# Rework of the GpSimd layer-norm tail into tensor_tensor steps, and adjacency masking moved one piece ahead on VectorE

A Trainium2 kernel in raw Bass, reviewed for correctness before it was run.

## The reference

~~~python
import numpy as np
import jax
import jax.numpy as jnp
def _softmax(x, axis=-1):
    return jax.nn.softmax(x, axis=axis)
def _gelu(x):
    return jax.nn.gelu(x, approximate=True)
def _silu(x):
    return jax.nn.silu(x)
def _sigmoid(x):
    return jax.nn.sigmoid(x)
def _layernorm(x, axis=-1, eps=1e-05):
    m = jnp.mean(x, axis=axis, keepdims=True)
    v = jnp.var(x, axis=axis, keepdims=True)
    return (x - m) / jnp.sqrt(v + eps)
def _scatter_add(tgt, idx, src, axis=0):
    return tgt.at[idx].add(src)
def _segment_sum(src, seg, n):
    return jax.ops.segment_sum(src, seg, n)
kernel_name = 'mk_adj_resnorm_d1_adj_r2_4f5836'
def setup_inputs(seed: int=0):
    np.random.seed(seed)
    _w = jnp.asarray
    def _rec_inputs():
        import jax
        import jax.numpy as jnp
        _gk = jax.random.key(seed)
        x = -0.0005207 + 1.001 * jax.random.normal(jax.random.fold_in(_gk, 1), (4096, 128), jnp.float32)
        _a = jax.random.bernoulli(jax.random.fold_in(_gk, 2), 0.000976562, (4096, 4096))
        _a = jnp.logical_or(_a, jnp.swapaxes(_a, -1, -2))
        _a = jnp.logical_or(_a, jnp.eye(4096, dtype=bool))
        adj = _a.astype(jnp.int32)
        return (x, adj)
    x, adj = _rec_inputs()
    def _L0_gnn_setup():
        import math
        import jax, jax.numpy as jnp
        import numpy as np
        N = 4096
        F_IN = 128
        F_OUT = 128
        key = jax.random.key(seed)
        ks = jax.random.split(key, 9)
        s = 1.0 / math.sqrt(F_IN)
        return {'x': jax.random.normal(ks[0], (N, F_IN), dtype=jnp.float32), 'adj': jax.random.randint(ks[1], (N, N), 0, 2, dtype=jnp.int32), 'Wq': jax.random.uniform(ks[2], (F_OUT, F_IN), jnp.float32, -s, s), 'bq': jax.random.uniform(ks[3], (F_OUT,), jnp.float32, -s, s), 'Wk': jax.random.uniform(ks[4], (F_OUT, F_IN), jnp.float32, -s, s), 'bk': jax.random.uniform(ks[5], (F_OUT,), jnp.float32, -s, s), 'Wv': jax.random.uniform(ks[6], (F_OUT, F_IN), jnp.float32, -s, s), 'bv': jax.random.uniform(ks[7], (F_OUT,), jnp.float32, -s, s)}
    _L0_gnn_all = _L0_gnn_setup()
    _L0_gnn_in = {k: v for k, v in _L0_gnn_all.items() if k in ('Wq', 'bq', 'Wk', 'bk', 'Wv', 'bv')}
    del _L0_gnn_all
    return {'x': x, 'adj': adj, 'L0_gnn_Wq': _L0_gnn_in['Wq'], 'L0_gnn_bq': _L0_gnn_in['bq'], 'L0_gnn_Wk': _L0_gnn_in['Wk'], 'L0_gnn_bk': _L0_gnn_in['bk'], 'L0_gnn_Wv': _L0_gnn_in['Wv'], 'L0_gnn_bv': _L0_gnn_in['bv']}
def reference(x, adj, L0_gnn_Wq, L0_gnn_bq, L0_gnn_Wk, L0_gnn_bk, L0_gnn_Wv, L0_gnn_bv):
    import jax
    import jax.numpy as jnp
    def _L0_gnn_ref(x, adj, Wq, bq, Wk, bk, Wv, bv):
        import math
        import jax, jax.numpy as jnp
        import numpy as np
        N = 4096
        F_IN = 128
        F_OUT = 128
        q = x @ Wq.T + bq
        k = x @ Wk.T + bk
        v = x @ Wv.T + bv
        d = q.shape[-1]
        scores = q @ k.T / jnp.sqrt(jnp.asarray(d, q.dtype))
        neg = jnp.asarray(-9000000000000000.0, scores.dtype)
        scores = jnp.where(adj > 0, scores, neg)
        attention = jax.nn.softmax(scores, axis=-1)
        att = attention @ v
        return jax.nn.elu(att)
    x = _layernorm(x + _L0_gnn_ref(x, adj, L0_gnn_Wq, L0_gnn_bq, L0_gnn_Wk, L0_gnn_bk, L0_gnn_Wv, L0_gnn_bv), axis=-1)
    return x
_drawn_inputs = setup_inputs
def setup_inputs(seed=0):
    import zlib
    import numpy as np
    out = dict(_drawn_inputs(seed))
    spreads = {}
    factors = {'L0_gnn_bq': 8.0, 'L0_gnn_bk': 8.0}
    for name, (base, spread) in spreads.items():
        noise = np.random.default_rng([zlib.crc32(name.encode()), seed]).standard_normal(out[name].shape)
        drawn = base * np.exp(spread * noise) if base else spread * noise
        out[name] = jnp.asarray(drawn.astype(out[name].dtype))
    for name, factor in factors.items():
        out[name] = (out[name] * factor).astype(out[name].dtype)
    return out
~~~

## The kernel before

This version passed the check below.

~~~python
from contextlib import ExitStack
import concourse.bass as bass
from concourse import mybir
ALU = mybir.AluOpType
ACT = mybir.ActivationFunctionType
AX_X = mybir.AxisListType.X
F32 = mybir.dt.float32
F16 = mybir.dt.float16
I32 = mybir.dt.int32
P = 128
STEPS = 8
BANK = 512
PIECE = 2 * BANK
MASKED = -9000000000000000.0
EPS = 1e-5
P_SCALE = 2.0 ** 15
LAG_EXP = STEPS + 1
LAG_T = STEPS + 3
LAG_LO = STEPS + 4
LAG_PV = STEPS + 5
PSLOTS = 4
POOL_OPS = 10
def attention_kernel(nc, x, adj, wq, bq, wk, bk, wv, bv, out):
    N, D = x.shape
    TILES = N // P
    PIECES = N // PIECE
    BLOCKS = BANK // P
    SCALE = float(D) ** -0.5
    VW = 2 * D + 2
    assert D == P and N == STEPS * BANK and TILES % 2 == 0
    with ExitStack() as ctx:
        def sb(name, shape, dt):
            return ctx.enter_context(nc.sbuf_tensor(name, shape, dt))
        def psum(name, shape):
            return ctx.enter_context(nc.psum_tensor(name, shape, F32))
        def sem(name):
            return ctx.enter_context(nc.semaphore(name))
        ps_scores = [psum(f"ps_scores{n}", [P, PIECE]) for n in range(2)]
        ps_t = [psum(f"ps_t{n}", [P, BANK]) for n in range(2)]
        ps_out = [psum(f"ps_out{n}", [P, BANK]) for n in range(2)]
        x_rows = sb("x_rows", [P, TILES, D], F32)
        x_t = sb("x_t", [P, N], F32)
        w_rows = sb("w_rows", [P, 3, D], F32)
        w_t = sb("w_t", [P, 3, D], F32)
        b_cols = sb("b_cols", [P, 2], F32)
        bq_scaled = sb("bq_scaled", [P, 1], F32)
        bv_row = sb("bv_row", [1, D], F32)
        ones_row = sb("ones_row", [1, P], F32)
        ident = sb("ident", [P, P], F32)
        q_hi = sb("q_hi", [P, N], F16)
        q_lo = sb("q_lo", [P, N], F16)
        k_hi = sb("k_hi", [P, N], F16)
        k_lo = sb("k_lo", [P, N], F16)
        v_parts = sb("v_parts", [P, TILES, VW], F16)
        adj_sb = [sb(f"adj{n}", [P, N], I32) for n in range(2)]
        mask_sb = [a[:, :].bitcast(F32) for a in adj_sb]
        s_sb = [sb(f"scores{n}", [P, N], F32) for n in range(2)]
        max_parts = sb("max_parts", [P, 2, PIECES], F32)
        neg_max = sb("neg_max", [P, 2], F32)
        p_hi = sb("p_hi", [P, PSLOTS, BANK], F16)
        p_lo = sb("p_lo", [P, PSLOTS, BANK], F16)
        recip = sb("recip", [P, 2], F32)
        att2 = sb("att2", [P, 2, 2 * D], F32)
        att = sb("att", [P, 2, D], F32)
        neg = sb("neg", [P, 2, D], F32)
        pos = sb("pos", [P, 2, D], F32)
        exp_neg = sb("exp_neg", [P, 2, D], F32)
        res = sb("res", [P, 2, D], F32)
        y = sb("y", [P, 2, D], F32)
        act_junk = sb("act_junk", [P, D], F32)
        y_sum = sb("y_sum", [P, 2], F32)
        neg_mean = sb("neg_mean", [P, 2], F32)
        sq_sum = sb("sq_sum", [P, 2], F32)
        var = sb("var", [P, 2], F32)
        rstd = sb("rstd", [P, 2], F32)
        minus_half = sb("minus_half", [P, 1], F32)
        y_out = sb("y_out", [P, 2, D], F32)
        w_in = sem("w_in")
        x_in = [sem(f"x_in{n}") for n in range(4)]
        consts_set = sem("consts_set")
        ident_set = sem("ident_set")
        wt_ready = sem("wt_ready")
        wt_copied = sem("wt_copied")
        bq_ready = sem("bq_ready")
        xt_ready = sem("xt_ready")
        xt_copied = sem("xt_copied")
        proj_ready = sem("proj_ready")
        proj_hi = sem("proj_hi")
        proj_lo = sem("proj_lo")
        adj_in = [[sem(f"adj_in{n}_{c}") for c in range(PIECES)] for n in range(2)]
        mask_ready = sem("mask_ready")
        scores_ready = sem("scores_ready")
        masked_ready = sem("masked_ready")
        max_ready = sem("max_ready")
        exp_done = sem("exp_done")
        pt_ready = sem("pt_ready")
        phi_ready = sem("phi_ready")
        plo_ready = sem("plo_ready")
        pv_done = sem("pv_done")
        recip_ready = sem("recip_ready")
        att_ready = sem("att_ready")
        expneg_ready = sem("expneg_ready")
        ysum_ready = sem("ysum_ready")
        sqsum_ready = sem("sqsum_ready")
        pool_done = sem("pool_done")
        stored = [sem(f"stored{n}") for n in range(2)]
        x_tiled = x.rearrange("(t p) d -> p t d", p=P)
        adj_tiled = adj.rearrange("(t p) m -> t p m", p=P)
        out_tiled = out.rearrange("(t p) d -> t p d", p=P)
        XQ = TILES // 4
        def ps_xt(g):
            return ps_scores[g // 2 % 2][:, g % 2 * BANK:(g % 2 + 1) * BANK]
        def ps_proj(g):
            return (ps_t + ps_out)[g % 4]
        NPROJ = 3 * STEPS
        block = ctx.enter_context(nc.Block())
        @block.sync
        def _(sp):
            sp.dma_start(w_rows[:, 1, :], wk).then_inc(w_in, 16)
            sp.dma_start(w_rows[:, 0, :], wq).then_inc(w_in, 16)
            sp.dma_start(w_rows[:, 2, :], wv).then_inc(w_in, 16)
            for n in range(4):
                sp.dma_start(x_rows[:, n * XQ:(n + 1) * XQ, :], x_tiled[:, n * XQ:(n + 1) * XQ, :]).then_inc(x_in[n], 16)
            def load(i, slot, first):
                for c in range(PIECES):
                    if not first:
                        sp.wait_ge(masked_ready, PIECES * (i - 2) + c + 1)
                    cols = slice(c * PIECE, (c + 1) * PIECE)
                    sp.dma_start(adj_sb[slot][:, cols], adj_tiled[i, :, cols]).then_inc(adj_in[slot][c], 16)
            def store(i, slot):
                sp.wait_ge(pool_done, POOL_OPS * (i + 1))
                sp.dma_start(out_tiled[i], y_out[:, slot, :]).then_inc(stored[slot], 16)
            load(0, 0, True)
            load(1, 1, True)
            load(2, 0, False)
            load(3, 1, False)
            with sp.Fori(1, TILES // 2 - 1) as pair:
                for n in range(2):
                    load(2 * pair + n + 2, n, False)
                    store(2 * pair + n - 2, n)
            for i in range(TILES - 4, TILES):
                store(i, i % 2)
            for n in range(2):
                sp.wait_ge(stored[n], 16 * (TILES // 2))
        @block.gpsimd
        def _(pool):
            nc.gpsimd.memset(ident[:, :], 0.0).then_inc(consts_set, 1)
            nc.gpsimd.memset(ones_row[:, :], 1.0).then_inc(consts_set, 1)
            nc.gpsimd.memset(minus_half[:, :], -0.5).then_inc(consts_set, 1)
            nc.gpsimd.memset(v_parts[:, :, 2 * D:VW], 1.0).then_inc(consts_set, 1)
            pool.wait_ge(consts_set, 4)
            nc.gpsimd.affine_select(out=ident[:, :], in_=ident[:, :], compare_op=ALU.not_equal, fill=1.0,
                                    base=0, pattern=[[-1, P]], channel_multiplier=1).then_inc(ident_set, 1)
            def finish(i, s):
                done = [POOL_OPS * i]
                def step(ins):
                    done[0] = done[0] + 1
                    ins.then_inc(pool_done, 1)
                def own():
                    pool.wait_ge(pool_done, done[0])
                pool.wait_ge(att_ready, i + 1)
                step(nc.gpsimd.tensor_tensor(att[:, s, :], att2[:, s, 0:D], att2[:, s, D:2 * D], ALU.add))
                own()
                step(nc.gpsimd.tensor_scalar(neg[:, s, :], att[:, s, :], 0.0, None, ALU.min))
                step(nc.gpsimd.tensor_scalar(pos[:, s, :], att[:, s, :], 0.0, None, ALU.max))
                own()
                step(nc.gpsimd.tensor_tensor(res[:, s, :], pos[:, s, :], x_rows[:, bass.ds(i, 1), :], ALU.add))
                pool.wait_ge(expneg_ready, i + 1)
                step(nc.gpsimd.tensor_scalar(exp_neg[:, s, :], exp_neg[:, s, :], -1.0, None, ALU.add))
                own()
                step(nc.gpsimd.tensor_tensor(y[:, s, :], res[:, s, :], exp_neg[:, s, :], ALU.add))
                pool.wait_ge(ysum_ready, i + 1)
                step(nc.gpsimd.tensor_scalar(neg_mean[:, s:s + 1], y_sum[:, s:s + 1], -1.0 / D, None, ALU.mult))
                pool.wait_ge(sqsum_ready, i + 1)
                step(nc.gpsimd.tensor_scalar(var[:, s:s + 1], sq_sum[:, s:s + 1], 1.0 / D, EPS, ALU.mult, ALU.add))
                own()
                step(nc.gpsimd.tensor_tensor(rstd[:, s:s + 1], var[:, s:s + 1], minus_half[:, :], ALU.pow))
                own()
                step(nc.gpsimd.tensor_scalar(y_out[:, s, :], y[:, s, :], neg_mean[:, s:s + 1], rstd[:, s:s + 1],
                                             ALU.add, ALU.mult))
            def finish_tile(i, s, first):
                if not first:
                    pool.wait_ge(stored[s], 8 * (i - s))
                finish(i, s)
            finish_tile(0, 0, True)
            finish_tile(1, 1, True)
            with pool.Fori(1, TILES // 2) as pair:
                for n in range(2):
                    finish_tile(2 * pair + n, n, False)
        @block.scalar
        def _(act):
            act.dma_start(b_cols[:, 0:1], bq.rearrange("(p a) -> p a", a=1)).then_inc(w_in, 16)
            act.dma_start(b_cols[:, 1:2], bk.rearrange("(p a) -> p a", a=1)).then_inc(w_in, 16)
            act.dma_start(bv_row[:, :], bv.rearrange("(a d) -> a d", a=1)).then_inc(w_in, 16)
            act.wait_ge(wt_ready, 1)
            for n, scale in enumerate((SCALE, 1.0, 1.0)):
                nc.scalar.activation(w_t[:, n, :], ps_t[0][:, n * D:(n + 1) * D], ACT.Copy, scale=scale).then_inc(wt_copied, 1)
            act.wait_ge(w_in, 16 * 6)
            nc.scalar.activation(bq_scaled[:, :], b_cols[:, 0:1], ACT.Copy, scale=SCALE).then_inc(bq_ready, 1)
            for g in range(STEPS):
                act.wait_ge(xt_ready, g + 1)
                nc.scalar.activation(x_t[:, g * BANK:(g + 1) * BANK], ps_xt(g), ACT.Copy).then_inc(xt_copied, 1)
            act.wait_ge(bq_ready, 1)
            for n in range(NPROJ):
                which, g = divmod(n, STEPS)
                cols = slice(g * BANK, (g + 1) * BANK)
                act.wait_ge(proj_ready, n + 1)
                if which == 0:
                    ins = nc.scalar.activation(k_hi[:, cols], ps_proj(n)[:, :], ACT.Identity, bias=b_cols[:, 1:2])
                elif which == 1:
                    ins = nc.scalar.activation(q_hi[:, cols], ps_proj(n)[:, :], ACT.Identity, bias=bq_scaled[:, :])
                else:
                    ins = nc.scalar.activation(v_parts[:, g * BLOCKS:(g + 1) * BLOCKS, D:2 * D],
                                               ps_proj(n)[:, :].rearrange("p (b d) -> p b d", d=D), ACT.Copy)
                ins.then_inc(proj_hi, 1)
            def exp_piece(i, s, c):
                if c == 0:
                    act.wait_ge(max_ready, i + 1)
                cols = slice(c * PIECE, (c + 1) * PIECE)
                nc.scalar.activation(s_sb[s][:, cols], s_sb[s][:, cols], ACT.Exp,
                                     bias=neg_max[:, s:s + 1]).then_inc(exp_done, 1)
            def high_part(i, g, first):
                act.wait_ge(pt_ready, STEPS * i + g + 1)
                if not first:
                    act.wait_ge(pv_done, STEPS * i + g + 1 - PSLOTS)
                nc.scalar.activation(p_hi[:, g % PSLOTS, :], ps_t[g % 2][:, :], ACT.Copy, scale=P_SCALE).then_inc(phi_ready, 1)
            def attention(i, s):
                act.wait_ge(recip_ready, i + 1)
                nc.scalar.activation(att2[:, s, :], ps_out[s][:, 0:2 * D], ACT.Copy, scale=recip[:, s:s + 1]).then_inc(att_ready, 1)
            def elu_exp(i, s):
                act.wait_ge(pool_done, POOL_OPS * i + 2)
                nc.scalar.activation(exp_neg[:, s, :], neg[:, s, :], ACT.Exp).then_inc(expneg_ready, 1)
            def row_sum(i, s):
                act.wait_ge(pool_done, POOL_OPS * i + 6)
                nc.scalar.activation(act_junk[:, :], y[:, s, :], ACT.Copy, accum_out=y_sum[:, s:s + 1]).then_inc(ysum_ready, 1)
            def square_sum(i, s):
                act.wait_ge(pool_done, POOL_OPS * i + 7)
                nc.scalar.activation(act_junk[:, :], y[:, s, :], ACT.Square, bias=neg_mean[:, s:s + 1],
                                     accum_out=sq_sum[:, s:s + 1]).then_inc(sqsum_ready, 1)
            def period(i, s, has_exp=True, has_last=True, has_first=True, warm=True):
                for j in range(STEPS):
                    g = (j - LAG_T) % STEPS
                    if j < LAG_T - STEPS and has_last:
                        high_part(i - 2, g, False)
                    if j >= LAG_T - STEPS and has_first:
                        high_part(i - 1, g, not warm and g < PSLOTS)
                    if has_last:
                        if j == 5:
                            attention(i - 2, s)
                        if j == 6:
                            elu_exp(i - 2, s)
                        if j == 7:
                            row_sum(i - 2, s)
                    if j % 2 == 1 and has_exp:
                        exp_piece(i - 1, 1 - s, j // 2)
                    if has_last and j == 7:
                        square_sum(i - 2, s)
            period(1, 1, has_last=False, warm=False)
            with act.Fori(1, TILES // 2) as pair:
                for n in range(2):
                    period(2 * pair + n, n)
            period(TILES, 0, has_exp=True)
            period(TILES + 1, 1, has_exp=False, has_first=False)
        @block.vector
        def _(dve):
            for n in range(NPROJ):
                which, g = divmod(n, STEPS)
                cols = slice(g * BANK, (g + 1) * BANK)
                dve.wait_ge(proj_hi, n + 1)
                if which == 0:
                    ins = nc.vector.scalar_tensor_tensor(out=k_lo[:, cols], in0=ps_proj(n)[:, :], scalar=b_cols[:, 1:2],
                                                         in1=k_hi[:, cols], op0=ALU.add, op1=ALU.subtract)
                elif which == 1:
                    ins = nc.vector.scalar_tensor_tensor(out=q_lo[:, cols], in0=ps_proj(n)[:, :], scalar=bq_scaled[:, :],
                                                         in1=q_hi[:, cols], op0=ALU.add, op1=ALU.subtract)
                else:
                    rows = slice(g * BLOCKS, (g + 1) * BLOCKS)
                    ins = nc.vector.tensor_tensor(v_parts[:, rows, 0:D], ps_proj(n)[:, :].rearrange("p (b d) -> p b d", d=D),
                                                  v_parts[:, rows, D:2 * D], ALU.subtract)
                ins.then_inc(proj_lo, 1)
            def mask_piece(i, s, c):
                cols = slice(c * PIECE, (c + 1) * PIECE)
                dve.wait_ge(adj_in[s][c], 8 * (i - s) + 16)
                nc.vector.tensor_scalar(mask_sb[s][:, cols], adj_sb[s][:, cols], 0.0, MASKED,
                                        ALU.is_le, ALU.mult).then_inc(mask_ready, 1)
            def masked_piece(i, s, c, first):
                cols = slice(c * PIECE, (c + 1) * PIECE)
                dve.wait_ge(scores_ready, PIECES * i + c + 1)
                dve.wait_ge(mask_ready, PIECES * i + c + 1)
                if not first:
                    dve.wait_ge(pt_ready, STEPS * (i - 2) + 2 * c + 2)
                nc.vector.tensor_tensor_reduce(out=s_sb[s][:, cols], in0=ps_scores[c % 2][:, :], in1=mask_sb[s][:, cols],
                                               scale=1.0, scalar=-3.0e38, op0=ALU.add, op1=ALU.max,
                                               accum_out=max_parts[:, s, c:c + 1]).then_inc(masked_ready, 1)
            def row_max(i, s):
                dve.wait_ge(masked_ready, PIECES * (i + 1))
                nc.vector.tensor_reduce(neg_max[:, s:s + 1], max_parts[:, s, :], AX_X, ALU.max,
                                        negate=True).then_inc(max_ready, 1)
            def low_part(i, g):
                dve.wait_ge(phi_ready, STEPS * i + g + 1)
                nc.vector.scalar_tensor_tensor(out=p_lo[:, g % PSLOTS, :], in0=ps_t[g % 2][:, :], scalar=P_SCALE,
                                               in1=p_hi[:, g % PSLOTS, :], op0=ALU.mult, op1=ALU.subtract).then_inc(plo_ready, 1)
            def reciprocal(i, s):
                dve.wait_ge(pv_done, STEPS * (i + 1))
                nc.vector.reciprocal(recip[:, s:s + 1], ps_out[s][:, 2 * D:2 * D + 1]).then_inc(recip_ready, 1)
            def period(i, s, has_scores=True, has_last=True, has_first=True, warm=True):
                for j in range(STEPS):
                    g = (j - LAG_LO) % STEPS
                    if j < LAG_LO - STEPS and has_last:
                        low_part(i - 2, g)
                    if j >= LAG_LO - STEPS and has_first:
                        low_part(i - 1, g)
                    if j == 5 and has_last:
                        reciprocal(i - 2, s)
                    if has_scores:
                        if j % 2 == 0:
                            mask_piece(i, s, j // 2)
                        else:
                            masked_piece(i, s, j // 2, not warm)
                        if j == STEPS - 1:
                            row_max(i, s)
            period(0, 0, has_last=False, has_first=False, warm=False)
            period(1, 1, has_last=False, warm=False)
            with dve.Fori(1, TILES // 2) as pair:
                for n in range(2):
                    period(2 * pair + n, n)
            period(TILES, 0, has_scores=False)
            period(TILES + 1, 1, has_scores=False, has_first=False)
        @block.tensor
        def _(pe):
            pe.wait_ge(ident_set, 1)
            pe.wait_ge(w_in, 16 * 6)
            for n in range(3):
                last = nc.tensor.transpose(ps_t[0][:, n * D:(n + 1) * D], w_rows[:, n, :], ident[:, :])
            last.then_inc(wt_ready, 1)
            for g in range(STEPS):
                if g % 2 == 0:
                    pe.wait_ge(x_in[g // 2], 16)
                if g >= 4:
                    pe.wait_ge(xt_copied, g - 3)
                for b in range(BLOCKS):
                    last = nc.tensor.transpose(ps_xt(g)[:, b * P:(b + 1) * P], x_rows[:, g * BLOCKS + b, :], ident[:, :])
                last.then_inc(xt_ready, 1)
            pe.wait_ge(wt_copied, 3)
            for n in range(NPROJ):
                which, g = divmod(n, STEPS)
                if which == 0:
                    pe.wait_ge(xt_copied, g + 1)
                if n >= 4:
                    pe.wait_ge(proj_lo, n - 3)
                if which < 2:
                    last = nc.tensor.matmul(ps_proj(n)[:, :], w_t[:, 1 - which, :], x_t[:, g * BANK:(g + 1) * BANK],
                                            start=True, stop=True)
                else:
                    for b in range(BLOCKS):
                        t = g * BLOCKS + b
                        nc.tensor.matmul(ps_proj(n)[:, b * D:(b + 1) * D], x_t[:, t * P:(t + 1) * P], w_t[:, 2, :],
                                         start=True, stop=False)
                        last = nc.tensor.matmul(ps_proj(n)[:, b * D:(b + 1) * D], ones_row[:, :], bv_row[:, :],
                                                start=False, stop=True)
                last.then_inc(proj_ready, 1)
            def scores(i, j, first):
                c = j // 2
                place = ps_scores[c % 2][:, j % 2 * BANK:(j % 2 + 1) * BANK]
                cols = slice(j * BANK, (j + 1) * BANK)
                rows = bass.ds(i * P, P)
                if j % 2 == 0 and not (first and c < 2):
                    pe.wait_ge(masked_ready, PIECES * i + c - 1)
                nc.tensor.matmul(place, q_hi[:, rows], k_hi[:, cols], start=True, stop=False)
                nc.tensor.matmul(place, q_hi[:, rows], k_lo[:, cols], start=False, stop=False)
                last = nc.tensor.matmul(place, q_lo[:, rows], k_hi[:, cols], start=False, stop=True)
                if j % 2 == 1:
                    last.then_inc(scores_ready, 1)
            def transposes(i, s, g, first):
                pe.wait_ge(exp_done, PIECES * i + g // 2 + 1)
                if not (first and g < 2):
                    pe.wait_ge(plo_ready, STEPS * i + g - 1)
                for b in range(BLOCKS):
                    k = g * BLOCKS + b
                    last = nc.tensor.transpose(ps_t[g % 2][:, b * P:(b + 1) * P], s_sb[s][:, k * P:(k + 1) * P], ident[:, :])
                last.then_inc(pt_ready, 1)
            def values(i, s, g, first):
                pe.wait_ge(plo_ready, STEPS * i + g + 1)
                if g == 0 and not first:
                    pe.wait_ge(att_ready, i - 1)
                for b in range(BLOCKS):
                    k = g * BLOCKS + b
                    blk = slice(b * P, (b + 1) * P)
                    nc.tensor.matmul(ps_out[s][:, 0:2 * D + 1], p_hi[:, g % PSLOTS, blk], v_parts[:, k, 0:2 * D + 1],
                                     start=(k == 0), stop=False)
                    last = nc.tensor.matmul(ps_out[s][:, D:2 * D + 1], p_lo[:, g % PSLOTS, blk], v_parts[:, k, D:2 * D + 1],
                                            start=False, stop=(k == TILES - 1))
                last.then_inc(pv_done, 1)
            def period(i, s, has_scores=True, has_last=True, has_first=True, warm=True):
                for j in range(STEPS):
                    if has_scores:
                        scores(i, j, not warm and s == 0)
                    g = (j - LAG_T) % STEPS
                    if j < LAG_T - STEPS and has_last:
                        transposes(i - 2, s, g, False)
                    if j >= LAG_T - STEPS and has_first:
                        transposes(i - 1, 1 - s, g, not warm)
                    g = (j - LAG_PV) % STEPS
                    if j < LAG_PV - STEPS and has_last:
                        values(i - 2, s, g, False)
                    if j >= LAG_PV - STEPS and has_first:
                        values(i - 1, 1 - s, g, not warm)
            pe.wait_ge(proj_lo, NPROJ)
            period(0, 0, has_last=False, has_first=False, warm=False)
            period(1, 1, has_last=False, warm=False)
            with pe.Fori(1, TILES // 2) as pair:
                for n in range(2):
                    period(2 * pair + n, n)
            period(TILES, 0, has_scores=False)
            period(TILES + 1, 1, has_scores=False, has_first=False)
_INS = ["x", "adj", "L0_gnn_Wq", "L0_gnn_bq", "L0_gnn_Wk", "L0_gnn_bk", "L0_gnn_Wv", "L0_gnn_bv"]
def kernel(**inputs):
    import numpy as _np
    import concourse.bacc as _bacc
    from concourse.bass_utils import run_bass_kernel_spmd as _run
    nc = _bacc.Bacc("TRN2", target_bir_lowering=False, num_devices=1)
    arrays, args = {}, []
    for name in _INS:
        a = _np.ascontiguousarray(inputs[name])
        arrays[f"in_{name}_dram"] = a
        args.append(nc.dram_tensor(f"in_{name}_dram", a.shape, mybir.dt.from_np(a.dtype), kind="ExternalInput").ap())
    out = nc.dram_tensor("out_0_dram", inputs["x"].shape, F32, kind="ExternalOutput").ap()
    attention_kernel(nc, *args, out)
    r = _run(nc, [arrays], core_ids=[0])
    return r.results[0]["out_0_dram"]
~~~

## The change

The change rewrites the per-tile GpSimd finish so that most scalar steps become `tensor_tensor` operations against a small constant table. The ELU's -1 is folded into the positive branch, and the centred rows are computed while ScalarE is still summing squares. On VectorE, each adjacency mask is now produced one piece early, just before the previous piece's `tensor_tensor_reduce`, so the wait for a mask should already be met. The last pair of tiles is peeled out of the VectorE loop so that no mask is prefetched past the final tile.

~~~diff
--- before.py
+++ after.py
@@ -18,9 +18,9 @@
 LAG_T = STEPS + 3
 LAG_LO = STEPS + 4
 LAG_PV = STEPS + 5
 PSLOTS = 4
-POOL_OPS = 10
+POOL_OPS = 11
 def attention_kernel(nc, x, adj, wq, bq, wk, bk, wv, bv, out):
     N, D = x.shape
     TILES = N // P
     PIECES = N // PIECE
@@ -72,9 +72,11 @@
         neg_mean = sb("neg_mean", [P, 2], F32)
         sq_sum = sb("sq_sum", [P, 2], F32)
         var = sb("var", [P, 2], F32)
         rstd = sb("rstd", [P, 2], F32)
-        minus_half = sb("minus_half", [P, 1], F32)
+        stat_consts = sb("stat_consts", [P, 4], F32)
+        var_eps = sb("var_eps", [P, 2], F32)
+        centred = sb("centred", [P, 2, D], F32)
         y_out = sb("y_out", [P, 2, D], F32)
         w_in = sem("w_in")
         x_in = [sem(f"x_in{n}") for n in range(4)]
         consts_set = sem("consts_set")
@@ -145,11 +147,12 @@
         @block.gpsimd
         def _(pool):
             nc.gpsimd.memset(ident[:, :], 0.0).then_inc(consts_set, 1)
             nc.gpsimd.memset(ones_row[:, :], 1.0).then_inc(consts_set, 1)
-            nc.gpsimd.memset(minus_half[:, :], -0.5).then_inc(consts_set, 1)
+            for n, value in enumerate((-1.0 / D, 1.0 / D, EPS, -0.5)):
+                nc.gpsimd.memset(stat_consts[:, n:n + 1], value).then_inc(consts_set, 1)
             nc.gpsimd.memset(v_parts[:, :, 2 * D:VW], 1.0).then_inc(consts_set, 1)
-            pool.wait_ge(consts_set, 4)
+            pool.wait_ge(consts_set, 7)
             nc.gpsimd.affine_select(out=ident[:, :], in_=ident[:, :], compare_op=ALU.not_equal, fill=1.0,
                                     base=0, pattern=[[-1, P]], channel_multiplier=1).then_inc(ident_set, 1)
             def finish(i, s):
                 done = [POOL_OPS * i]
@@ -157,28 +160,30 @@
                     done[0] = done[0] + 1
                     ins.then_inc(pool_done, 1)
                 def own():
                     pool.wait_ge(pool_done, done[0])
+                one = slice(s, s + 1)
                 pool.wait_ge(att_ready, i + 1)
                 step(nc.gpsimd.tensor_tensor(att[:, s, :], att2[:, s, 0:D], att2[:, s, D:2 * D], ALU.add))
-                own()
                 step(nc.gpsimd.tensor_scalar(neg[:, s, :], att[:, s, :], 0.0, None, ALU.min))
-                step(nc.gpsimd.tensor_scalar(pos[:, s, :], att[:, s, :], 0.0, None, ALU.max))
+                step(nc.gpsimd.tensor_scalar(pos[:, s, :], att[:, s, :], 0.0, -1.0, ALU.max, ALU.add))
                 own()
                 step(nc.gpsimd.tensor_tensor(res[:, s, :], pos[:, s, :], x_rows[:, bass.ds(i, 1), :], ALU.add))
+                own()
                 pool.wait_ge(expneg_ready, i + 1)
-                step(nc.gpsimd.tensor_scalar(exp_neg[:, s, :], exp_neg[:, s, :], -1.0, None, ALU.add))
-                own()
                 step(nc.gpsimd.tensor_tensor(y[:, s, :], res[:, s, :], exp_neg[:, s, :], ALU.add))
                 pool.wait_ge(ysum_ready, i + 1)
-                step(nc.gpsimd.tensor_scalar(neg_mean[:, s:s + 1], y_sum[:, s:s + 1], -1.0 / D, None, ALU.mult))
+                step(nc.gpsimd.tensor_tensor(neg_mean[:, one], y_sum[:, one], stat_consts[:, 0:1], ALU.mult))
+                own()
+                step(nc.gpsimd.tensor_tensor(centred[:, s, :], y[:, s, :], neg_mean[:, one].to_broadcast([P, D]), ALU.add))
                 pool.wait_ge(sqsum_ready, i + 1)
-                step(nc.gpsimd.tensor_scalar(var[:, s:s + 1], sq_sum[:, s:s + 1], 1.0 / D, EPS, ALU.mult, ALU.add))
-                own()
-                step(nc.gpsimd.tensor_tensor(rstd[:, s:s + 1], var[:, s:s + 1], minus_half[:, :], ALU.pow))
-                own()
-                step(nc.gpsimd.tensor_scalar(y_out[:, s, :], y[:, s, :], neg_mean[:, s:s + 1], rstd[:, s:s + 1],
-                                             ALU.add, ALU.mult))
+                step(nc.gpsimd.tensor_tensor(var[:, one], sq_sum[:, one], stat_consts[:, 1:2], ALU.mult))
+                own()
+                step(nc.gpsimd.tensor_tensor(var_eps[:, one], var[:, one], stat_consts[:, 2:3], ALU.add))
+                own()
+                step(nc.gpsimd.tensor_tensor(rstd[:, one], var_eps[:, one], stat_consts[:, 3:4], ALU.pow))
+                own()
+                step(nc.gpsimd.tensor_tensor(y_out[:, s, :], centred[:, s, :], rstd[:, one].to_broadcast([P, D]), ALU.mult))
             def finish_tile(i, s, first):
                 if not first:
                     pool.wait_ge(stored[s], 8 * (i - s))
                 finish(i, s)
@@ -230,12 +235,12 @@
             def elu_exp(i, s):
                 act.wait_ge(pool_done, POOL_OPS * i + 2)
                 nc.scalar.activation(exp_neg[:, s, :], neg[:, s, :], ACT.Exp).then_inc(expneg_ready, 1)
             def row_sum(i, s):
-                act.wait_ge(pool_done, POOL_OPS * i + 6)
+                act.wait_ge(pool_done, POOL_OPS * i + 5)
                 nc.scalar.activation(act_junk[:, :], y[:, s, :], ACT.Copy, accum_out=y_sum[:, s:s + 1]).then_inc(ysum_ready, 1)
             def square_sum(i, s):
-                act.wait_ge(pool_done, POOL_OPS * i + 7)
+                act.wait_ge(pool_done, POOL_OPS * i + 6)
                 nc.scalar.activation(act_junk[:, :], y[:, s, :], ACT.Square, bias=neg_mean[:, s:s + 1],
                                      accum_out=sq_sum[:, s:s + 1]).then_inc(sqsum_ready, 1)
             def period(i, s, has_exp=True, has_last=True, has_first=True, warm=True):
                 for j in range(STEPS):
@@ -282,14 +287,18 @@
                 cols = slice(c * PIECE, (c + 1) * PIECE)
                 dve.wait_ge(adj_in[s][c], 8 * (i - s) + 16)
                 nc.vector.tensor_scalar(mask_sb[s][:, cols], adj_sb[s][:, cols], 0.0, MASKED,
                                         ALU.is_le, ALU.mult).then_inc(mask_ready, 1)
-            def masked_piece(i, s, c, first):
+            def masked_piece(i, s, c, first, last_tile):
                 cols = slice(c * PIECE, (c + 1) * PIECE)
-                dve.wait_ge(scores_ready, PIECES * i + c + 1)
-                dve.wait_ge(mask_ready, PIECES * i + c + 1)
                 if not first:
                     dve.wait_ge(pt_ready, STEPS * (i - 2) + 2 * c + 2)
+                dve.wait_ge(mask_ready, PIECES * i + c + 1)
+                dve.wait_ge(scores_ready, PIECES * i + c + 1)
+                if c < PIECES - 1:
+                    mask_piece(i, s, c + 1)
+                elif not last_tile:
+                    mask_piece(i + 1, 1 - s, 0)
                 nc.vector.tensor_tensor_reduce(out=s_sb[s][:, cols], in0=ps_scores[c % 2][:, :], in1=mask_sb[s][:, cols],
                                                scale=1.0, scalar=-3.0e38, op0=ALU.add, op1=ALU.max,
                                                accum_out=max_parts[:, s, c:c + 1]).then_inc(masked_ready, 1)
             def row_max(i, s):
@@ -302,9 +311,9 @@
                                                in1=p_hi[:, g % PSLOTS, :], op0=ALU.mult, op1=ALU.subtract).then_inc(plo_ready, 1)
             def reciprocal(i, s):
                 dve.wait_ge(pv_done, STEPS * (i + 1))
                 nc.vector.reciprocal(recip[:, s:s + 1], ps_out[s][:, 2 * D:2 * D + 1]).then_inc(recip_ready, 1)
-            def period(i, s, has_scores=True, has_last=True, has_first=True, warm=True):
+            def period(i, s, has_scores=True, has_last=True, has_first=True, warm=True, last_tile=False):
                 for j in range(STEPS):
                     g = (j - LAG_LO) % STEPS
                     if j < LAG_LO - STEPS and has_last:
                         low_part(i - 2, g)
@@ -312,19 +321,20 @@
                         low_part(i - 1, g)
                     if j == 5 and has_last:
                         reciprocal(i - 2, s)
                     if has_scores:
-                        if j % 2 == 0:
-                            mask_piece(i, s, j // 2)
-                        else:
-                            masked_piece(i, s, j // 2, not warm)
+                        if j % 2 == 1:
+                            masked_piece(i, s, j // 2, not warm, last_tile)
                         if j == STEPS - 1:
                             row_max(i, s)
+            mask_piece(0, 0, 0)
             period(0, 0, has_last=False, has_first=False, warm=False)
             period(1, 1, has_last=False, warm=False)
-            with dve.Fori(1, TILES // 2) as pair:
+            with dve.Fori(1, TILES // 2 - 1) as pair:
                 for n in range(2):
                     period(2 * pair + n, n)
+            period(TILES - 2, 0)
+            period(TILES - 1, 1, last_tile=True)
             period(TILES, 0, has_scores=False)
             period(TILES + 1, 1, has_scores=False, has_first=False)
         @block.tensor
         def _(pe):
~~~

## The check

The check is the build for the chip, then a run in the instruction-level simulator with its race detector on. The run must end, and the outputs must be finite and agree with the reference within bounds. The ways it can end:

A. it passes
B. a data race: two accesses to the same memory (SBUF, PSUM or DRAM) that nothing orders, a PSUM bank conflict among them
C. a semaphore race: a wait that different increments can meet, or an increment or clear that is not ordered with a wait and can change what the wait sees
D. deadlock or hang: instructions wait on each other for ever, whether the build finds the cycle, the simulator stops, or the run times out
E. NaN or inf turns up in an output or on the way
F. wrong values: finite, but they differ from the reference by more than the check allows
G. a read of memory that was never written or still holds another tile's data, or an access out of bounds
H. the build refuses the kernel: no space, an operand or instruction that the hardware rules do not allow, or a check of the builder such as low-precision accumulation
I. the chip stops the program with an error

## The review, before the run

**GpSimd chain, counts.** The steps in `finish` are att 1, neg 2, pos 3, res 4, y 5, neg_mean 6, centred 7, var 8, var_eps 9, rstd 10, y_out 11. That matches `POOL_OPS = 11`.
- `elu_exp` waits for +2 (neg), `row_sum` for +5 (y) and `square_sum` for +6 (neg_mean). All three name the right step.
- The store waits for `POOL_OPS * (i + 1)`, which is y_out.

**GpSimd chain, ordering on the engine itself.** Each read of an earlier step needs a wait that covers it:
- res reads pos: `own()` at 3 covers it.
- y reads res: the new `own()` at 4 covers it. exp_neg is covered by `expneg_ready`.
- centred reads y and neg_mean: `own()` at 6.
- var_eps reads var: `own()` at 8. rstd reads var_eps: `own()` at 9. y_out reads rstd and centred: `own()` at 10.
- neg and pos read att: **no wait**. The old `own()` between `step(nc.gpsimd.tensor_tensor(att[:, s, :], ...))` and `step(nc.gpsimd.tensor_scalar(neg[:, s, :], att[:, s, :], ...))` is gone.

The first `own()` now comes after pos, when `done[0]` is 11i + 3. Step 2 can therefore start while step 1's write of `att[:, s, :]` has not been confirmed. The only earlier wait is `att_ready`, which concerns ScalarE's att2.

The Trainium skill's GPSIMD Engine Reference says that completion gates whatever waits on the semaphore and does not hold back the next Pool instruction. Its stated stale-read case is across cores. Here both instructions cover the same 128 partitions, so each core reads its own 16, and silicon may well give the right bytes.

A detector that works from semaphores still has no edge from the write to either read. Every other same-engine read-after-write in this kernel carries one, `act.wait_ge(bq_ready, 1)`, `row_max` on `masked_ready`, and the remaining `own()` calls among them. This is the place that deserves the least trust.

**Other reuse in the tail.**
- att2 is rewritten two tiles later, after ScalarE's own `pool_done` waits for tile i-2.
- neg, y, y_sum, sq_sum and exp_neg are each closed by the expneg, ysum or sqsum handshakes.
- `act_junk`: `square_sum` waits for step 6, which waited for `ysum_ready`.
- centred is rewritten two tiles later, behind several `own()` waits. y_out is guarded by `stored[s]`.

**Constants.** There are seven memsets (ident, ones_row, four stat columns, v_parts) against `wait_ge(consts_set, 7)`. The four columns are disjoint.

**VectorE prefetch.** One mask is issued before period 0. Each `masked_piece` then issues one more, except the last, for 128 in all over 32 tiles × 4 pieces.
- The wait for `PIECES * i + c + 1` therefore covers exactly the mask about to be read.
- The loop covers tiles 2 to 29. Tiles 30 and 31 are peeled, and only tile 31 sets `last_tile`.
- For `mask_piece(i + 1, 1 - s, 0)`, `8 * (i - s) + 16` gives 16 per load of that slot, for either parity.
- SP reloads a piece only after `masked_ready` from its reduce, so a prefetched mask cannot be overwritten.

**Deadlock.** In period i the prefetch may need `load(i + 1)` piece 0. That load needs masked piece 0 of tile i-1 and, on SP, `store(i - 4)`. The finish of tile i-4 depends on work in period i-2 or earlier. VectorE has passed both, so there is no cycle.

**PSUM.** Bank use and matmul flags are unchanged. The scores, pt and mask waits are reordered, and all still precede the reduce.

**Numerics.** `max(att,0) - 1 + x + exp(min(att,0))` is the same ELU residual with fp32 rounding. `sq_sum/D + EPS` followed by pow -0.5 is unchanged in value.

**Build.** The additions cost about 1 KiB per partition, with roughly 165 KiB in use. The `[P, 1]` broadcasts are step-0 reads of fp32 data. Small residual risk.

Chances: A 19%, B 72%, C 2%, D 2%, E 1%, F 1%, G 1%, H 2%, I 0%.
Forecast: B

## The result

The version failed with a data race.

~~~text
RaceCondition: Single-core race (core 0)
READ(att) without proper synchronization with prior op WRITE(att) which is Pool instruction #14, but this READ is only synchronized with Pool instructions through #13.
Prior Instruction I-210 :  PL TensorTensor wait:S[att_ready]>=1 out=[dt.float32@att_set:[[256, 128], [1, 128]]] in=[dt.float32@att2_set:[[512, 128], [1, 128]], dt.float32@att2_set+128:[[512, 128], [1, 128]]] op=AluOpType.add  update:S[pool_done]++1
Current Instruction I-211 :  PL TensorScalarPtr out=[dt.float32@neg_set:[[256, 128], [1, 128]]] in=[dt.float32@att_set:[[256, 128], [1, 128]], 0] op0=AluOpType.min reverse0=False op1=AluOpType.bypass reverse1=False apply_transpose=False is_tensor_scalar_addr=False is_scalar_tensor_tensor=False is_tensor_tensor_scan=False negate_second_output=False  update:S[pool_done]++1
~~~

## The repair

A later version passed the same check. Against the failing version:

~~~diff
--- before.py
+++ after.py
@@ -19,7 +19,7 @@
 LAG_LO = STEPS + 4
 LAG_PV = STEPS + 5
 PSLOTS = 4
-POOL_OPS = 11
+POOL_OPS = 10
 def attention_kernel(nc, x, adj, wq, bq, wk, bk, wv, bv, out):
     N, D = x.shape
     TILES = N // P
@@ -73,7 +73,8 @@
         sq_sum = sb("sq_sum", [P, 2], F32)
         var = sb("var", [P, 2], F32)
         rstd = sb("rstd", [P, 2], F32)
-        stat_consts = sb("stat_consts", [P, 4], F32)
+        stat_consts = sb("stat_consts", [P, 5], F32)
+        expm1 = sb("expm1", [P, 2, D], F32)
         var_eps = sb("var_eps", [P, 2], F32)
         centred = sb("centred", [P, 2, D], F32)
         y_out = sb("y_out", [P, 2, D], F32)
@@ -101,6 +102,7 @@
         pv_done = sem("pv_done")
         recip_ready = sem("recip_ready")
         att_ready = sem("att_ready")
+        relu_ready = sem("relu_ready")
         expneg_ready = sem("expneg_ready")
         ysum_ready = sem("ysum_ready")
         sqsum_ready = sem("sqsum_ready")
@@ -148,10 +150,10 @@
         def _(pool):
             nc.gpsimd.memset(ident[:, :], 0.0).then_inc(consts_set, 1)
             nc.gpsimd.memset(ones_row[:, :], 1.0).then_inc(consts_set, 1)
-            for n, value in enumerate((-1.0 / D, 1.0 / D, EPS, -0.5)):
+            for n, value in enumerate((-1.0 / D, 1.0 / D, EPS, -0.5, -1.0)):
                 nc.gpsimd.memset(stat_consts[:, n:n + 1], value).then_inc(consts_set, 1)
             nc.gpsimd.memset(v_parts[:, :, 2 * D:VW], 1.0).then_inc(consts_set, 1)
-            pool.wait_ge(consts_set, 7)
+            pool.wait_ge(consts_set, 8)
             nc.gpsimd.affine_select(out=ident[:, :], in_=ident[:, :], compare_op=ALU.not_equal, fill=1.0,
                                     base=0, pattern=[[-1, P]], channel_multiplier=1).then_inc(ident_set, 1)
             def finish(i, s):
@@ -164,13 +166,12 @@
                 one = slice(s, s + 1)
                 pool.wait_ge(att_ready, i + 1)
                 step(nc.gpsimd.tensor_tensor(att[:, s, :], att2[:, s, 0:D], att2[:, s, D:2 * D], ALU.add))
-                step(nc.gpsimd.tensor_scalar(neg[:, s, :], att[:, s, :], 0.0, None, ALU.min))
-                step(nc.gpsimd.tensor_scalar(pos[:, s, :], att[:, s, :], 0.0, -1.0, ALU.max, ALU.add))
+                pool.wait_ge(relu_ready, 2 * i + 1)
+                step(nc.gpsimd.tensor_tensor(res[:, s, :], pos[:, s, :], x_rows[:, bass.ds(i, 1), :], ALU.add))
+                pool.wait_ge(expneg_ready, i + 1)
+                step(nc.gpsimd.tensor_tensor(expm1[:, s, :], exp_neg[:, s, :], stat_consts[:, 4:5].to_broadcast([P, D]), ALU.add))
                 own()
-                step(nc.gpsimd.tensor_tensor(res[:, s, :], pos[:, s, :], x_rows[:, bass.ds(i, 1), :], ALU.add))
-                own()
-                pool.wait_ge(expneg_ready, i + 1)
-                step(nc.gpsimd.tensor_tensor(y[:, s, :], res[:, s, :], exp_neg[:, s, :], ALU.add))
+                step(nc.gpsimd.tensor_tensor(y[:, s, :], res[:, s, :], expm1[:, s, :], ALU.add))
                 pool.wait_ge(ysum_ready, i + 1)
                 step(nc.gpsimd.tensor_tensor(neg_mean[:, one], y_sum[:, one], stat_consts[:, 0:1], ALU.mult))
                 own()
@@ -233,13 +234,16 @@
                 act.wait_ge(recip_ready, i + 1)
                 nc.scalar.activation(att2[:, s, :], ps_out[s][:, 0:2 * D], ACT.Copy, scale=recip[:, s:s + 1]).then_inc(att_ready, 1)
             def elu_exp(i, s):
-                act.wait_ge(pool_done, POOL_OPS * i + 2)
-                nc.scalar.activation(exp_neg[:, s, :], neg[:, s, :], ACT.Exp).then_inc(expneg_ready, 1)
+                act.wait_ge(pool_done, POOL_OPS * i + 1)
+                nc.scalar.activation(pos[:, s, :], att[:, s, :], ACT.Relu).then_inc(relu_ready, 1)
+                nc.scalar.activation(neg[:, s, :], att[:, s, :], ACT.Relu, scale=-1.0).then_inc(relu_ready, 1)
+                act.wait_ge(relu_ready, 2 * i + 2)
+                nc.scalar.activation(exp_neg[:, s, :], neg[:, s, :], ACT.Exp, scale=-1.0).then_inc(expneg_ready, 1)
             def row_sum(i, s):
-                act.wait_ge(pool_done, POOL_OPS * i + 5)
+                act.wait_ge(pool_done, POOL_OPS * i + 4)
                 nc.scalar.activation(act_junk[:, :], y[:, s, :], ACT.Copy, accum_out=y_sum[:, s:s + 1]).then_inc(ysum_ready, 1)
             def square_sum(i, s):
-                act.wait_ge(pool_done, POOL_OPS * i + 6)
+                act.wait_ge(pool_done, POOL_OPS * i + 5)
                 nc.scalar.activation(act_junk[:, :], y[:, s, :], ACT.Square, bias=neg_mean[:, s:s + 1],
                                      accum_out=sq_sum[:, s:s + 1]).then_inc(sqsum_ready, 1)
             def period(i, s, has_exp=True, has_last=True, has_first=True, warm=True):
~~~

## Which parts matter

Each of these was run through the same check:

- only the part of the repair at lines 151 to 154 (from `for n, value in enumerate((-1.0 / D, 1.0 / D, EPS, -0.5)):`) of the failing version: was refused by the build ("IndexError: slice (Some(4), Some(5), None) for dimension 1 is out of range [0, 4] for [128, 4] /   line 438, in kernel: attention_kernel(nc, *args, out) /   line 147, in attention_kernel: @block.gpsimd")
- the repair without its part at lines 22 to 22 (from `POOL_OPS = 11`) of the failing version: deadlocked ("DeadlockException: Deadlock detected! / simulate(): machine quiescent with 17 timeline(s) still parked — deadlock: /   core 0 I-1392: parked on SemWait { wait: SyncWait { sync_type: semaphore, id: 127, ant_name: Some("exp_done"), wait_mode: sem_ge_reg, wait_value: None, wait_reg: Some("PE_tmp_1388") }, receive_overhead_ns: 12 }")
- the repair without its part at lines 151 to 154 (from `for n, value in enumerate((-1.0 / D, 1.0 / D, EPS, -0.5)):`) of the failing version: read memory that it had not written, or went out of bounds ("RuntimeError: Attempt to read data for sbuf tensor stat_consts (id: 42) accessed memory that's uninitialized")
- the repair without its part at lines 236 to 242 (from `act.wait_ge(pool_done, POOL_OPS * i + 2)`) of the failing version: deadlocked ("DeadlockException: Deadlock detected! / simulate(): machine quiescent with 19 timeline(s) still parked — deadlock: /   core 0 I-1571: parked on SemWait { wait: SyncWait { sync_type: semaphore, id: 127, ant_name: Some("exp_done"), wait_mode: sem_ge_reg, wait_value: None, wait_reg: Some("PE_tmp_1567") }, receive_overhead_ns: 12 }")
- only the part of the repair at lines 22 to 22 (from `POOL_OPS = 11`) of the failing version: failed with a data race, as before
- only the part of the repair at lines 76 to 76 (from `stat_consts = sb("stat_consts", [P, 4], F32)`) of the failing version: failed with a data race, as before

## Why

**The fault.** In `finish`, the failing version lost the `own()` that stood between these two lines:

`step(nc.gpsimd.tensor_tensor(att[:, s, :], att2[:, s, 0:D], att2[:, s, D:2 * D], ALU.add))`
`step(nc.gpsimd.tensor_scalar(neg[:, s, :], att[:, s, :], 0.0, None, ALU.min))`

The first line writes `att` and increments `pool_done`. The second reads `att` and waits for nothing. The first `own()` now stands after `pos`, too late for either reader.

**How the message comes about.** I-210 carries `wait:S[att_ready]>=1` and writes at offset 0 of `att`. Since the wait value is i + 1 and the offset is that of s = 0, this is tile 0, in `finish_tile(0, 0, True)` before the loop. I-211 is the `min` into `neg`, and its printed form shows no wait. The detector counts I-210 as Pool instruction #14 and finds the read ordered only through #13. Program order on the engine does not count as an edge. `att_ready` concerns ScalarE's write of `att2`, so it says nothing about `att`. The `pos` step reads `att` with the same gap; the tool stopped at the first report and does not name it.

**What the repair does.** It takes both reads of `att` away from GpSimd. ScalarE now computes `pos` and `neg` with `ACT.Relu`, after `act.wait_ge(pool_done, POOL_OPS * i + 1)`. That value is reached by the increment on the `att` step, so both reads are ordered after the write. GpSimd then waits for `relu_ready` at `2 * i + 1` before it reads `pos`. This cures the missing order; it does not hide it.

The other lines follow from that move:
- The Pool steps fall from 11 to 10: `neg` and `pos` leave and `expm1` arrives. Hence `POOL_OPS = 10`, and the waits in `row_sum` and `square_sum` become +4 and +5.
- The -1 moves from `pos` to `expm1`, which needs a fifth column of `stat_consts`, its memset and a count of 8.

**What the runs of parts show.**
- `POOL_OPS` alone, or the `stat_consts` and `expm1` allocations alone, leave the race.
- The memset part alone does not build: column 4 is outside a four-column tensor. The repair without it reads `stat_consts` uninitialised.
- The repair without the `POOL_OPS` part deadlocks. By the code, tile 1's `att` step brings `pool_done` to 10 + 1 = 11. Pool next waits for `relu_ready` at 3. ScalarE's `elu_exp`, which would raise it, first waits for `pool_done` at 11 + 1 = 12.
- The repair without the ScalarE part deadlocks. Pool stops after tile 0's `att` step, waiting for `relu_ready`, which nothing increments. ScalarE then waits in `elu_exp` for `pool_done` at a value Pool never reaches.

In both deadlocks the tool line printed is a wait on `exp_done` with a `PE_tmp` register. The two stalls above are worked out from the code and agree with it, since `exp_piece` at j = 7 comes after `elu_exp` at j = 6.

**What has nothing to do with it.** The mask prefetch on VectorE, the peeled last tiles, `centred`, `var_eps` and the pow step are unchanged in the version that passes.

**Not settled.** No run isolates the rewritten `finish` lines. The smallest repair the evidence supports is to put `own()` back directly after the `att` step. It would wait for `pool_done` at 11i + 1 and cover `neg` and `pos`. The version before the change had it there and passed; on the failing version this is not run.

## On a chip

It is open whether a chip would return wrong data. The Trainium skill's GPSIMD Engine Reference says a following Pool instruction may start before the earlier one is complete, but its measured stale read is of partitions that another core wrote, and here both instructions cover the same 128 partitions, so each core reads what it wrote itself. No chip run is shown, so only the checker's objection is certain.

## The review in hindsight

The forecast was right, and for the right pair of instructions. What decided it was listing each read of an earlier Pool step next to the wait that covers it, which left "neg and pos read att: **no wait**". The review then noted that the first `own()` comes after `pos`, at 11i + 3, and that `att_ready` concerns another tensor. It also separated what silicon may do from what a detector working on semaphores can see, instead of letting the shared partitions excuse the gap. Its findings that the prefetch counts and the remaining `own()` calls are sound fit the repaired version, which keeps the prefetch and most of those waits and passes. No real flaw shows in the steps that mattered.

## What to carry to other kernels

When a chain of operations on one engine is rewritten, list every step that reads an earlier step's output and find the wait that covers that very increment. The race detector took no order from program order on GpSimd, so a wait placed after a reading step does not protect that step. When steps move to another engine, recount every wait that uses the per-tile step count: with `POOL_OPS` left at its old value, the repair deadlocked.
